# A change to a kernel

A Trainium2 kernel in raw Bass. Each change is traced through the code before it is run; then its result is given, and at the end why.

## The inputs

From the reference program:

~~~python
kernel_name = 'mk_prb_d1_jaxref_r4_9857e3'
_drawn_inputs = setup_inputs
def setup_inputs(seed: int=0):
    np.random.seed(seed)
    _w = jnp.asarray
    def _L0_attn_setup():
        import jax, jax.numpy as jnp
        import numpy as np
        import math
        DIM, NHEAD, WINDOW = (256, 16, 128)
        DK = DIM // NHEAD
        key = jax.random.key(seed)
        k1, k2, k3 = jax.random.split(key, 3)
        x = jax.random.normal(k1, (4, 512, DIM), dtype=jnp.float32)
        w_qkv = jax.random.normal(k2, (3 * DIM, DIM), dtype=jnp.float32) * (1.0 / math.sqrt(DIM))
        w_proj = jax.random.normal(k3, (DIM, DIM), dtype=jnp.float32) * (1.0 / math.sqrt(DIM))
        return {'x': x, 'w_qkv': w_qkv, 'w_proj': w_proj}
    _L0_attn_in = _L0_attn_setup()
    def _L0_ffn_setup():
        import jax, jax.numpy as jnp
        import numpy as np
        B, S, H, I, E, K = (2, 128, 256, 128, 64, 8)
        key = jax.random.key(seed)
        ks = jax.random.split(key, 8)
        return {'hidden_states': jax.random.normal(ks[0], (B, S, H), dtype=jnp.float32), 'router_w': jax.random.normal(ks[1], (H, E), dtype=jnp.float32) * 0.02, 'shared_gate_w': jax.random.normal(ks[2], (H, I), dtype=jnp.float32) * 0.02, 'shared_up_w': jax.random.normal(ks[3], (H, I), dtype=jnp.float32) * 0.02, 'shared_down_w': jax.random.normal(ks[4], (I, H), dtype=jnp.float32) * 0.02, 'expert_gate_k': jax.random.normal(ks[5], (E, H, I), dtype=jnp.float32) * 0.02, 'expert_up_k': jax.random.normal(ks[6], (E, H, I), dtype=jnp.float32) * 0.02, 'expert_down_k': jax.random.normal(ks[7], (E, I, H), dtype=jnp.float32) * 0.02}
    _L0_ffn_in = _L0_ffn_setup()
    _d = {'L0_attn_x': _L0_attn_in['x'], 'L0_attn_w_qkv': _L0_attn_in['w_qkv'], 'L0_attn_w_proj': _L0_attn_in['w_proj'], 'L0_ffn_router_w': _L0_ffn_in['router_w'], 'L0_ffn_shared_gate_w': _L0_ffn_in['shared_gate_w'], 'L0_ffn_shared_up_w': _L0_ffn_in['shared_up_w'], 'L0_ffn_shared_down_w': _L0_ffn_in['shared_down_w'], 'L0_ffn_expert_gate_k': _L0_ffn_in['expert_gate_k'], 'L0_ffn_expert_up_k': _L0_ffn_in['expert_up_k'], 'L0_ffn_expert_down_k': _L0_ffn_in['expert_down_k']}
    _x0 = _d['L0_attn_x']
    _d['L0_attn_x'] = jax.random.normal(jax.random.fold_in(jax.random.key(seed), 1), (4, 1024, 256), dtype=_x0.dtype)
    del _x0
    return _d
def setup_inputs(seed=0):
    import zlib
    import numpy as np
    out = dict(_drawn_inputs(seed))
    spreads = {}
    factors = {'L0_ffn_router_w': 8.0,
     'L0_ffn_shared_gate_w': 4.846,
     'L0_ffn_shared_up_w': 4.784,
     'L0_ffn_shared_down_w': 4.809,
     'L0_ffn_expert_gate_k': 8.0,
     'L0_ffn_expert_up_k': 8.0,
     'L0_ffn_expert_down_k': 8.0}
    for name, (base, spread) in spreads.items():
        noise = np.random.default_rng([zlib.crc32(name.encode()), seed]).standard_normal(out[name].shape)
        drawn = base * np.exp(spread * noise) if base else spread * noise
        out[name] = jnp.asarray(drawn.astype(out[name].dtype))
    for name, factor in factors.items():
        out[name] = (out[name] * factor).astype(out[name].dtype)
    return out
~~~

## The kernel

This version passes the check below. Parts that the changes do not touch are left out, as marked.

~~~python
from contextlib import ExitStack
from itertools import count
import numpy as np
import concourse.bass as bass
from concourse import mybir
F32 = mybir.dt.float32
BF16 = mybir.dt.bfloat16
F16 = mybir.dt.float16
I32 = mybir.dt.int32
ALU = mybir.AluOpType
ACT = mybir.ActivationFunctionType
AX = mybir.AxisListType
P = 128
B, T, D = 4, 1024, 256
NTOK = B * T
NTILE = NTOK // P
NH, DK = 16, 16
TT = T // P
NE, K, I = 64, 8, 128
# ... lines 20 to 22 left out
CH = 512
NCH = NTOK // CH
TPC = CH // P
# ... lines 26 to 29 left out
NU = B * NH
HG = 4
NG = NU // HG
NB_ROUTED = (NTOK * K) // P + NE
W_COL = D
ROW = D + NE
# ... lines 36 to 44 stand in the diff
E_F, AT_F, LOAD_F = range(3)
NFIELD = 3
NEW_BIT, PLACE_BIT = 7, 8
class Chain:
    def __init__(self, engine, semaphore, base=0):
        self.engine, self.semaphore, self.base, self.n = engine, semaphore, base, 0
    def done(self, instruction):
        instruction.then_inc(self.semaphore, 1)
        self.n += 1
    def wait(self):
        self.engine.wait_ge(self.semaphore, self.base + self.n)
# ... lines 56 to 62 stand in the diff
    def sem(name):
        return ctx.enter_context(nc.semaphore(name))
    wqk = sb("wqk", [P, 2, 2 * D])
    wvr = sb("wvr", [P, 2, D + NE])
    xin = sb("xin", [P, 2, TPC, D])
    xn = sb("xn", [P, 2, TPC, D])
    xT = sb("xT", [P, 2, 2, CH])
# ... lines 70 to 77 left out
    weights = sb("weights", [P, TPC, NE])
    best = sb("best", [P, TPC, K])
    rsum = sb("rsum", [P, 2, 2, TPC])
    consts_in, weights_in = sem("consts_in"), sem("weights_in")
    x_in = [sem("x_in0"), sem("x_in1")]
    consts_ready = sem("consts_ready")
    dve_a, dve_b, dve_c = sem("dve_a"), sem("dve_b"), sem("dve_c")
# ... lines 85 to 91 stand in the diff
    parts_free, rows_free = sem("parts_free"), sem("rows_free")
    vr_ready, vr_free = sem("vr_ready"), sem("vr_free")
    chosen_ready, share_ready, count_ready, count_read = (
        sem("chosen_ready"), sem("share_ready"), sem("count_ready"), sem("count_read"))
    weights_ready, rows_ready = sem("weights_ready"), sem("rows_ready")
# ... lines 97 to 102 left out
    with nc.Block() as block:
        @block.sync
        def _(sp):
            def load(c, j):
                sp.dma_start(xin[:, j, :, :], x[bass.ds(c * TPC, TPC), :, :].rearrange("n p c -> p n c")
                             ).then_inc(x_in[j], 16)
# ... lines 109 to 115 left out
            def step(c, b, j, last):
# ... lines 117 to 119 left out
                for o in range(4):
                    sp.wait_ge(lo_ready, c * 4 + o + 3)
                    for k in range(2):
                        at = bass.ds(b * (D // (HG * DK)) + (o % 2) * 2 + k, 1)
                        mine = parts[k * HG * DK:(k + 1) * HG * DK, j, o, :, :]
# ... lines 125 to 132 left out
                sp.sem_inc(parts_free, 1)
                sp.wait_ge(rows_out[j], b * 16 + 16)
                sp.sem_inc(rows_free, 1)
            chunks(sp, step)
        @block.scalar
        def _(act):
# ... lines 139 to 144 stand in the diff
                    act.wait_ge(vr_ready, c * 4 + t + 1)
                    nc.scalar.copy(v_sb[:, bass.ds(b * NH, NH), j * TPC + t, :],
                                   banks[4 + t % 2][:, 0:D].rearrange("p (h d) -> p h d", h=NH))
                    nc.scalar.activation(ex[:, j, t, :], banks[4 + t % 2][:, D:D + NE], ACT.Exp, scale=-1.0
                                         ).then_inc(vr_free, 1)
                act.wait_ge(parts_free, c + 1)
                for o in range(5):
# ... lines 152 to 155 left out
                    if o > 0:
                        act.wait_ge(rest_ready, c * 4 + o + 2)
                        nc.scalar.copy(parts[:, j, o - 1, 1, :], rest[:, (o - 1) % 2, :]).then_inc(mid_ready, 1)
# ... lines 159 to 164 left out
        def _(pool):
            pool.sem_inc(lo_ready, 2)
            pool.sem_inc(xn_copied, 2)
            def step(c, b, j, last):
# ... lines 169 to 186 left out
        def _(dve):
# ... lines 188 to 258 left out
            def count(c):
                dve.wait_ge(count_ready, c + 1)
                dve.wait_ge(dve_c, c + 1)
                nc.vector.tensor_tensor(slot[:, bass.ds(c * TPC, TPC), :],
                                        banks[6][:, 0:TPC * NE].rearrange("p (t e) -> p t e", t=TPC),
                                        base[:, bass.ds(c, 1), :].to_broadcast([P, TPC, NE]), ALU.add)
                nc.vector.tensor_tensor(base[:, bass.ds(c + 1, 1), :], base[:, bass.ds(c, 1), :],
                                        banks[7][:, 0:NE].unsqueeze(1), ALU.add).then_inc(dve_c, 1)
                dve.sem_inc(count_read, 1)
            def step(c, b, j, last):
                if not last:
                    normalise(c + 1, b + j, 1 - j)
                for o in range(2):
                    leave(c, j, o)
                count(c)
                leave(c, j, 2)
                chain = Chain(dve, dve_b, c * (4 + 2 * TPC))
                affinities(chain, c, j)
                leave(c, j, 3)
                if not (isinstance(c, int) and c >= NCH - 2):
                    variances(c + 2, b + 1, j)
                choose(chain, c, j)
# ... lines 281 to 295 left out
        def _(pe):
# ... lines 297 to 303 left out
            def count(c):
                pe.wait_ge(chosen_ready, c + 2)
                pe.wait_ge(count_read, c + 1)
                def tiles(n):
                    return chosen[:, bass.ds(c * TPC, n), :].rearrange("p n e -> p (n e)")
                nc.tensor.matmul(banks[6][:, 0:TPC * NE], before, tiles(TPC), start=True, stop=False,
                                 skip_group_check=True)
# ... lines 311 to 318 left out
            def step(c, b, j, last):
                pe.wait_ge(xT_ready, c + 1)
                for t in range(TPC):
                    pe.wait_ge(vr_free, c * 4 + t + 1)
                    for h in range(2):
                        done = nc.tensor.matmul(banks[4 + t % 2][:, 0:D + NE], xT[:, j, h, t * P:(t + 1) * P],
                                                wvr[:, h, :], start=(h == 0), stop=(h == 1))
                    done.then_inc(vr_ready, 1)
                for o in range(4):
# ... lines 328 to 333 stand in the diff
                        done = nc.tensor.matmul(banks[2 + o % 2][:, :], wqk[:, h, o * P:(o + 1) * P],
                                                xT[:, j, h, :], start=(h == 0), stop=(h == 1))
                    done.then_inc(qk_ready, 1)
            pe.sem_inc(turned, 1)
            pe.sem_inc(count_read, 1)
            pe.wait_ge(consts_ready, 1)
            transposes(0, 0)
            pe.wait_ge(consts_ready, 4)
# ... lines 342 to 355 stand in the diff
    top8 = sb("top8", [P, NTILE, K])
    cols = sb("cols", [P, 6, MB])
# ... lines 358 to 382 stand in the diff
            chain.wait()
            nblk, ends, some, one = (blk[:, k, :] for k in range(4))
            starts = nblk
            chain.done(nc.vector.tensor_copy(nblk, blk_i[:, :]))
            chain.done(nc.vector.memset(one, 1.0))
            chain.wait()
            chain.done(nc.vector.tensor_tensor_scan(ends, one, nblk, 0.0, ALU.mult, ALU.add))
            chain.done(nc.vector.tensor_scalar(some, nblk, 0.0, None, ALU.is_gt))
            chain.wait()
            chain.done(nc.vector.tensor_tensor(starts, ends, nblk, ALU.subtract))
            chain.wait()
            chain.done(nc.vector.tensor_scalar(starts, starts, float(P), 1.0, ALU.mult, ALU.add))
            chain.wait()
# ... lines 396 to 454 stand in the diff
            chain.wait()
            chain.done(nc.vector.tensor_tensor(upper[:, :], upper[:, :], nums[0], ALU.add))
# ... lines 457 to 484 stand in the diff
        return ctx.enter_context(nc.semaphore(name))
# ... lines 486 to 559 stand in the diff
        @block.gpsimd
        def _(pool):
            def step(i, q):
                if not first(i) or q > 1:
                    pool.wait_ge(act_ready, i * (2 * XR) + (q - 1) * XR)
                    pool.sem_inc(tick, 1)
                nc.gpsimd.tensor_copy(idx_ring[:, q, :], slot_ids[:, bass.ds(i * (2 * XR) + q * XR, XR)]
                                      ).then_inc(idx_ready, 1)
                pool.wait_ge(idx_ready, i * 2 + q + 1)
                for r in range(XR):
                    if not first(i) or q > 0:
                        pool.wait_ge(act_ready, i * (2 * XR) + (q * XR + r - XR + 1))
                        pool.sem_inc(tick, 1)
                    nc.gpsimd.indirect_dma_start(
                        out=xb[:, r, :], out_offset=None, in_=rows_d,
                        in_offset=bass.IndirectOffsetOnAxis(ap=idx_ring[:, q, r:r + 1], axis=0)
                    ).then_inc(x_in[r], 16)
            for q in range(2):
                step(0, q)
# ... lines 579 to 588 stand in the diff
                pe.wait_ge(x_in[r % XR], i * 16 + 16 * (r // XR + 1))
                if not first(i) or r > 1:
                    pe.wait_ge(xT_ready, i * XR + (r - 1))
                for h in range(2):
                    last = nc.tensor.transpose(banks[PX + r % 2][:, h * P:(h + 1) * P],
# ... lines 594 to 608 stand in the diff
                nc.tensor.transpose(banks[PA + r % 2][:, 0:P], a_sb[:, r % 2, :], ident[:, :]).then_inc(pa_ready, 1)
            def down(i, r, at):
# ... lines 611 to 640 stand in the diff
            def copy_x(i, r):
                if not first(i) or r > 1:
                    act.wait_ge(gu_ready, i * XR + (r - 1))
                act.wait_ge(px_ready, i * XR + r + 1)
                nc.scalar.copy(xT[:, r % 2, :, :].rearrange("p h q -> p (h q)"), banks[PX + r % 2][:, 0:D]
                               ).then_inc(xT_ready, 1)
            def silu(i, r):
                if not first(i) or r > 1:
                    act.wait_ge(act_ready, i * XR + (r - 1))
                act.wait_ge(gu_ready, i * XR + r + 1)
                nc.scalar.activation(gate[:, r % 2, :], banks[GU + r % 2][:, 0:I], ACT.Silu).then_inc(gate_ready, 1)
            def step(i):
                for r in range(XR):
                    if exists(i, r + 3):
                        copy_x(i, r + 3)
                    if exists(i, r + 2):
                        silu(i, r + 2)
# ... lines 658 to 663 left out
        @block.vector
        def _(dve):
            def product(i, r, e):
# ... lines 667 to 714 stand in the diff
    ident, cb, v_sb, idx8, banks, res = (keep[name] for name in ("ident", "cb", "v_sb", "idx8", "banks", "res"))
    ident_b, mask_prev, mask_next = (cb[:, k * P:(k + 1) * P] for k in (0, 3, 4))
    both_masks = cb[:, 3 * P:5 * P]
    def sb(name, shape, dt=F32):
        return ctx.enter_context(nc.sbuf_tensor(name, shape, dt))
    def sem(name):
        return ctx.enter_context(nc.semaphore(name))
    def sems(name, n):
        return [sem(f"{name}{i}") for i in range(n)]
    LA = TT
    HT = TT // 2
# ... lines 726 to 751 left out
    idx_ready, pool_tick, y_in, y_summed, y_added = (
        sem("idx_ready"), sem("pool_tick"), sems("y_in", 2), sem("y_summed"), sem("y_added"))
# ... lines 754 to 776 left out
    with nc.Block() as block:
        @block.sync
        def _(sp):
            def load(g, q, half):
                here = slice(half * HTOK, (half + 1) * HTOK)
                sp.dma_start(qk[0:KS, q, 0, :, here],
                             q_d[bass.ds(g, 1), :, :, :, here].rearrange("g n d h t -> (g n d) h t")
                             ).then_inc(qk_in[q][half], 16)
                for first, n, part in K_RUNS:
                    sp.dma_start(qk[first * DK:(first + n) * DK, q, 1, :, here],
                                 k_d[bass.ds(g, 1), part:part + n, :, :, here].rearrange("g n d h t -> (g n d) h t")
                                 ).then_inc(qk_in[q][half], 16)
# ... lines 789 to 1065 left out
def merge(nc, ctx, keep, onorm, w_proj, out):
    ident, banks, res = (keep[name] for name in ("ident", "banks", "res"))
    def sb(name, shape, dt=F32):
        return ctx.enter_context(nc.sbuf_tensor(name, shape, dt))
    def sem(name):
        return ctx.enter_context(nc.semaphore(name))
    wp = sb("wp", [P, 2, D])
    oT2 = sb("oT2", [P, 2, 2, P])
    wp_in, turned, turned_read, proj_ready, proj_read, stored = (
        sem("wp_in"), sem("turned_o"), sem("turned_read"), sem("proj_ready"), sem("proj_read"), sem("stored"))
    heads = onorm.rearrange("p t (b g) c -> p t b (g c)", b=B)
    with nc.Block() as block:
        @block.sync
        def _(sp):
            sp.dma_start(wp[:, :, :], w_proj).then_inc(wp_in, 16)
            for n in range(NTILE):
                sp.wait_ge(proj_read, n + 1)
                sp.dma_start(out[n, :, :], res[:, n, :]).then_inc(stored, 16)
            sp.wait_ge(stored, 16 * NTILE)
        @block.tensor
        def _(pe):
            def turn(n):
                if n > 1:
                    pe.wait_ge(turned_read, n - 1)
                for h in range(2):
                    last = nc.tensor.transpose(banks[n % 2][:, h * P:(h + 1) * P],
# ... lines 1092 to 1096 left out
            for n in range(NTILE):
# ... lines 1098 to 1102 left out
                for h in range(2):
                    last = nc.tensor.matmul(banks[2 + n % 2][:, 0:D], oT2[:, n % 2, h, :], wp[:, h, :],
# ... lines 1105 to 1107 left out
        def _(act):
            for n in range(NTILE):
                if n > 1:
                    act.wait_ge(proj_ready, n - 1)
                act.wait_ge(turned, n + 1)
                nc.scalar.copy(oT2[:, n % 2, :, :].rearrange("p h q -> p (h q)"), banks[n % 2][:, 0:D]
                               ).then_inc(turned_read, 1)
        @block.vector
        def _(dve):
            for n in range(NTILE):
                dve.wait_ge(proj_ready, n + 1)
                nc.vector.tensor_tensor(res[:, n, :], banks[2 + n % 2][:, 0:D], res[:, n, :], ALU.add
                                        ).then_inc(proj_read, 1)
def build(nc, x, w_qk, w_vr, w_proj, w_exp, c_f32, out):
    with ExitStack() as ctx:
        def sb(name, shape, dt=F32):
            return ctx.enter_context(nc.sbuf_tensor(name, shape, dt))
        def dram(name, shape, dt=F32):
            return nc.dram_tensor(name, shape, dt, kind="Internal").ap()
        psum = ctx.enter_context(nc.psum_tensor("psum", [P, 8, 512], F32))
        keep = {
# ... lines 1129 to 1133 left out
            "psum": psum, "banks": [psum[:, i, :] for i in range(8)],
            "w_sh": sb("w_sh", [P, WCOLS]),
            "ident": sb("ident", [P, P]), "cb": sb("consts_bf16", [P, 5 * P], BF16),
            "v_sb": sb("v_sb", [P, NU, TT, DK]),
# ... lines 1138 to 1158 stand in the diff
            merge(nc, inner, keep, onorm, w_proj, out)
def constants():
    r, c = np.arange(P)[:, None], np.arange(P)[None, :]
# ... lines 1162 to 1168 stand in the diff
    f[:, 6 * P:6 * P + MB] = r + P * np.arange(MB)[None, :]
    f[:, 6 * P + MB:6 * P + 2 * MB] = f[:, 6 * P:6 * P + MB] - 1
    f[:, IOTA:IOTA + NB_ROUTED] = np.arange(NB_ROUTED)[None, :]
    tile = np.arange(NTILE)[None, :]
# ... lines 1173 to 1202 left out
~~~

## The check

Each version is built for the chip and then run in the instruction-level simulator with its race detector on. The run must end, and the outputs must be finite and agree with the reference within bounds. A version can fail by a data race, a semaphore race, a deadlock, NaN or inf, wrong values, a read of memory that it has not written, or a refusal by the build. The simulator fills memory that was never written with NaN and refuses most reads of bytes that still belong to an earlier tile.

## Change 1, to the kernel above

~~~diff
--- before.py
+++ after.py
@@ -36,9 +36,11 @@
 WCOLS = 2 * 2 * I + D
 XR = 16
 WR = 8
+AHEAD = 6
 YR = 4
 MB = 3
 HIGH = NTOK // 2 - 1
+MINE = float(1 << 20)
 IOTA = 6 * P + 2 * MB
 VALUE = IOTA + NB_ROUTED
 NCONST = VALUE + NTILE
@@ -56,7 +58,7 @@
 def project(nc, ctx, x, w_qk, w_vr, c_f32, keep):
     q_d, k_d, rows_d = keep["q_d"], keep["k_d"], keep["rows_d"]
     ident, cb, v_sb, banks = keep["ident"], keep["cb"], keep["v_sb"], keep["banks"]
-    consts, chosen, base, slot, iota = keep["routing"]
+    consts, chosen, base, slot, iota, xT_all = keep["routing"]
     before, ones_b = cb[:, P:2 * P], cb[:, 2 * P:3 * P]
     def sb(name, shape, dt=F32):
         return ctx.enter_context(nc.sbuf_tensor(name, shape, dt))
@@ -85,7 +87,7 @@
     VN = 22
     tick = sem("project_tick")
     xn_ready = sem("xn_ready")
-    xn_copied, turned, xT_ready = sem("xn_copied"), sem("turned"), sem("xT_ready")
+    xn_copied, turned, xT_ready, xT_kept = sem("xn_copied"), sem("turned"), sem("xT_ready"), sem("xT_kept")
     qk_ready, hi_ready, rest_ready, mid_ready, lo_ready = (
         sem("qk_ready"), sem("hi_ready"), sem("rest_ready"), sem("mid_ready"), sem("lo_ready"))
     parts_out, rows_out = [sem("parts_out0"), sem("parts_out1")], [sem("rows_out0"), sem("rows_out1")]
@@ -139,6 +141,8 @@
             def copy_xT(c, j):
                 act.wait_ge(turned, c + 2)
                 nc.scalar.copy(xT[:, j, :, :], keep["psum"][:, 0:2, :]).then_inc(xT_ready, 1)
+                at = bass.ds(c * CH, CH) if not isinstance(c, int) else slice(c * CH, (c + 1) * CH)
+                nc.scalar.copy(xT_all[:, :, at], keep["psum"][:, 0:2, :]).then_inc(xT_kept, 1)
             def step(c, b, j, last):
                 act.wait_ge(chosen_ready, c + 1)
                 for t in range(TPC):
@@ -328,6 +332,7 @@
                     if o == 2:
                         count(c)
                     if o == 2 and not last:
+                        pe.wait_ge(xT_kept, c + 1)
                         transposes(c + 1, 1 - j)
                     pe.wait_ge(rest_ready, c * 4 + o + 1)
                     for h in range(2):
@@ -342,14 +347,27 @@
             pe.wait_ge(weights_in, 32)
             chunks(pe, step)
             count(NCH)
-def route(nc, ctx, keep):
+def load_weights(sp, keep, w_exp, n, load):
+    expert = (load & ((1 << NEW_BIT) - 1)).with_bounds(min_val=0, max_val=NE - 1)
+    place = (load >> PLACE_BIT).with_bounds(min_val=0, max_val=WR - 1)
+    sp.dma_start(keep["wb"][:, bass.ds(place * WCOLS, WCOLS)],
+                 w_exp[bass.ds(expert, 1), :, :].rearrange("e p n -> p (e n)"),
+                 cond=(load >> NEW_BIT) & 1).then_inc(keep["w_in"][n % WR], 16)
+def fields(engine, keep, n, at, f, most):
+    regs = [engine.alloc_register(f"field{f}_{next(keep['number'])}") for k in range(n)]
+    engine.load(regs, keep["meta"][0:1, f, bass.ds(at, n)])
+    return [bass.RuntimeValue.of_register_unchecked(reg, min_val=0, max_val=most) for reg in regs]
+def route(nc, ctx, keep, x, w_exp):
     meta_d = keep["meta_d"]
-    consts, chosen, base, slot, iota = keep["routing"]
+    consts, chosen, base, slot, iota, xT_all = keep["routing"]
     meta, idx8, slot_ids, banks = keep["meta"], keep["idx8"], keep["slot_ids"], keep["banks"]
+    ident, res, w_sh = keep["ident"], keep["res"], keep["w_sh"]
     def sb(name, shape, dt=F32):
         return ctx.enter_context(nc.sbuf_tensor(name, shape, dt))
     def sem(name):
         return ctx.enter_context(nc.semaphore(name))
+    HB = 3
+    LANES_V = 2
     blk = sb("blk", [P, 4, NE])
     blk_i = sb("blk_i", [P, NE], I32)
     junk = sb("junk", [P, NE])
@@ -358,25 +376,44 @@
     meta_c = sb("meta_c", [P, NFIELD, MB], I32)
     place_i = sb("place_i", [P, 2, NTILE * K], I32)
     place = sb("place", [P, 2, NTILE * K])
-    hot_l = sb("hot_l", [P, 2, K, P], F16)
-    hot_b = sb("hot_b", [P, 2, K, NB_ROUTED], F16)
+    hot_l = sb("hot_l", [P, HB, K, P], F16)
+    hot_b = sb("hot_b", [P, HB, K, NB_ROUTED], F16)
     upper = sb("upper", [P, NB_ROUTED])
+    gate = sb("gate_s", [P, 2, CH])
+    aT = sb("aT_s", [P, 2, CH])
     value = consts[:, VALUE:VALUE + NTILE]
     dve_r, meta_ready, meta_out, meta_in = sem("dve_r"), sem("meta_ready"), sem("meta_out"), sem("meta_in")
-    hot_ready, hot_used, tokens_ready = sem("hot_ready"), sem("hot_used"), sem("tokens_ready")
-    HALF = NTILE // 2
+    place_ready, lanes_ready, blocks_ready, hot_used, tokens_ready = (
+        sem("place_ready"), sem("lanes_ready"), sem("blocks_ready"), sem("hot_used"), sem("tokens_ready"))
+    shared_in, res_in, gu_ready, gate_ready, act_ready, y_ready, y_taken, tick = (
+        sem("shared_in"), sem("res_in"), sem("gu_ready_s"), sem("gate_ready_s"), sem("act_ready_s"),
+        sem("y_ready_s"), sem("y_taken_s"), sem("route_tick"))
+    G, U, Y = 2, 4, 6
     with nc.Block() as block:
         @block.sync
         def _(sp):
+            sp.dma_start(w_sh[:, :], w_exp[NE, :, :]).then_inc(shared_in, 16)
+            for part in range(4):
+                tiles = slice(part * (NTILE // 4), (part + 1) * (NTILE // 4))
+                sp.dma_start(res[:, tiles, :], x[tiles, :, :].rearrange("n p c -> p n c")).then_inc(res_in, 16)
             sp.wait_ge(meta_ready, 1)
             sp.dma_start(meta_d.rearrange("f (c p) -> p f c", p=P), meta_c[:, :, :],
                          allow_slow_non_contiguous=True).then_inc(meta_out, 16)
             sp.wait_ge(meta_out, 16)
             sp.dma_start(meta[:, :, :], meta_d.unsqueeze(0)).then_inc(meta_in, 16)
             sp.wait_ge(meta_in, 16)
+            load = fields(sp, keep, AHEAD, 0, LOAD_F, (WR << PLACE_BIT) - 1)
+            for r in range(AHEAD):
+                load_weights(sp, keep, w_exp, r, load[r])
         @block.vector
         def _(dve):
             chain = Chain(dve, dve_r)
+            def product(c):
+                dve.wait_ge(gate_ready, c + 1)
+                if c > 1:
+                    dve.wait_ge(y_ready, (c - 1) * 2)
+                nc.vector.tensor_tensor(aT[:, c % 2, :], gate[:, c % 2, :], banks[U + c % 2], ALU.mult
+                                        ).then_inc(act_ready, 1)
             chain.done(nc.vector.tensor_scalar(blk_i[:, :], base[:, NCH + 1, :], float(P - 1), None, ALU.add))
             chain.wait()
             chain.done(nc.vector.tensor_scalar(blk_i[:, :], blk_i[:, :], 7, None, ALU.logical_shift_right))
@@ -396,59 +433,64 @@
             mine = slot[:, TPC:, :]
             chain.done(nc.vector.tensor_tensor(mine, mine, starts.unsqueeze(1).to_broadcast([P, NTILE, NE]), ALU.add))
             chain.wait()
-            chain.done(nc.vector.tensor_tensor(mine, mine, chosen[:, TPC:, :], ALU.mult))
-            chain.wait()
             for n in range(NTILE):
                 chain.done(nc.vector.max(top8[:, n, :], slot[:, TPC + n, :]))
             chain.wait()
-            chain.done(nc.vector.tensor_scalar(idx8[:, :, :], top8[:, :, :], -1.0, None, ALU.add))
+            chain.done(nc.vector.tensor_scalar(idx8[:, :, :], top8[:, :, :], -(MINE + 1.0), None, ALU.add))
             chain.wait()
             flat = idx8.rearrange("p n k -> p (n k)")
             chain.done(nc.vector.tensor_scalar(place_i[:, 0, :], flat, P - 1, None, ALU.bitwise_and))
             chain.done(nc.vector.tensor_scalar(place_i[:, 1, :], flat, 7, None, ALU.logical_shift_right))
             chain.wait()
             chain.done(nc.vector.tensor_copy(place[:, :, :], place_i[:, :, :]))
-            for c in range(MB):
-                for f, of, col in ((0, one, c), (1, some, c), (2, some, MB + c)):
-                    chain.done(nc.vector.scalar_tensor_tensor(
-                        junk[:, :], ends, consts[:, 6 * P + col:6 * P + col + 1], of, ALU.is_le, ALU.mult,
-                        accum_out=cols[:, f, c:c + 1]))
-                    chain.wait()
-            chain.done(nc.vector.tensor_copy(meta_c[:, AT_F, :], cols[:, 1, :]))
-            chain.done(nc.vector.tensor_scalar(cols[:, 4, :], cols[:, 0, :], float(NE), None, ALU.is_lt))
-            chain.done(nc.vector.tensor_tensor(cols[:, 3, :], cols[:, 1, :], cols[:, 2, :], ALU.subtract))
-            chain.wait()
-            chain.done(nc.vector.memset(cols[0:1, 3, 0:1], 1.0))
-            chain.done(nc.vector.tensor_scalar(meta_c[:, AT_F, :], meta_c[:, AT_F, :], WR - 1, None,
-                                               ALU.bitwise_and))
-            chain.done(nc.vector.tensor_scalar(cols[:, 0, :], cols[:, 0, :], float(NE - 1), None, ALU.min))
-            chain.wait()
-            chain.done(nc.vector.tensor_tensor(cols[:, 3, :], cols[:, 3, :], cols[:, 4, :], ALU.mult))
-            chain.done(nc.vector.tensor_copy(meta_c[:, E_F, :], cols[:, 0, :]))
-            chain.done(nc.vector.tensor_scalar(cols[:, 5, :], meta_c[:, AT_F, :], float(1 << PLACE_BIT), None,
-                                               ALU.mult))
-            chain.wait()
-            chain.done(nc.vector.tensor_scalar(meta_c[:, AT_F, :], meta_c[:, AT_F, :], WCOLS, None, ALU.mult))
-            chain.done(nc.vector.scalar_tensor_tensor(cols[:, 3, :], cols[:, 3, :], float(1 << NEW_BIT),
-                                                      cols[:, 0, :], ALU.mult, ALU.add))
-            chain.wait()
-            chain.done(nc.vector.tensor_tensor(meta_c[:, LOAD_F, :], cols[:, 3, :], cols[:, 5, :], ALU.add))
-            chain.wait()
-            dve.sem_inc(meta_ready, 1)
-            def hots(i, first):
-                for h in range(2):
-                    if not first:
-                        dve.wait_ge(hot_used, i * 2 + (h - 1))
-                    n = i * 2 + h
-                    for k in range(K):
-                        nc.vector.tensor_scalar(hot_l[:, h, k, :], iota[:, 0:P], place[:, 0, bass.ds(n * K + k, 1)],
-                                                value[:, bass.ds(n, 1)], ALU.is_equal, ALU.mult)
-                        last = nc.vector.tensor_scalar(hot_b[:, h, k, :], iota[:, :],
-                                                       place[:, 1, bass.ds(n * K + k, 1)], None, ALU.is_equal)
-                    last.then_inc(hot_ready, 1)
-            hots(0, True)
-            with dve.Fori(1, HALF) as i:
-                hots(i, False)
+            chain.wait()
+            dve.sem_inc(place_ready, 1)
+            for c in range(2):
+                product(c)
+            def table():
+                for c in range(MB):
+                    for f, of, col in ((0, one, c), (1, some, c), (2, some, MB + c)):
+                        chain.done(nc.vector.scalar_tensor_tensor(
+                            junk[:, :], ends, consts[:, 6 * P + col:6 * P + col + 1], of, ALU.is_le, ALU.mult,
+                            accum_out=cols[:, f, c:c + 1]))
+                        chain.wait()
+                chain.done(nc.vector.tensor_copy(meta_c[:, AT_F, :], cols[:, 1, :]))
+                chain.done(nc.vector.tensor_scalar(cols[:, 4, :], cols[:, 0, :], float(NE), None, ALU.is_lt))
+                chain.done(nc.vector.tensor_tensor(cols[:, 3, :], cols[:, 1, :], cols[:, 2, :], ALU.subtract))
+                chain.wait()
+                chain.done(nc.vector.memset(cols[0:1, 3, 0:1], 1.0))
+                chain.done(nc.vector.tensor_scalar(meta_c[:, AT_F, :], meta_c[:, AT_F, :], WR - 1, None,
+                                                   ALU.bitwise_and))
+                chain.done(nc.vector.tensor_scalar(cols[:, 0, :], cols[:, 0, :], float(NE - 1), None, ALU.min))
+                chain.wait()
+                chain.done(nc.vector.tensor_tensor(cols[:, 3, :], cols[:, 3, :], cols[:, 4, :], ALU.mult))
+                chain.done(nc.vector.tensor_copy(meta_c[:, E_F, :], cols[:, 0, :]))
+                chain.done(nc.vector.tensor_scalar(cols[:, 5, :], meta_c[:, AT_F, :], float(1 << PLACE_BIT), None,
+                                                   ALU.mult))
+                chain.wait()
+                chain.done(nc.vector.tensor_scalar(meta_c[:, AT_F, :], meta_c[:, AT_F, :], WCOLS, None, ALU.mult))
+                chain.done(nc.vector.scalar_tensor_tensor(cols[:, 3, :], cols[:, 3, :], float(1 << NEW_BIT),
+                                                          cols[:, 0, :], ALU.mult, ALU.add))
+                chain.wait()
+                chain.done(nc.vector.tensor_tensor(meta_c[:, LOAD_F, :], cols[:, 3, :], cols[:, 5, :], ALU.add))
+                chain.wait()
+                dve.sem_inc(meta_ready, 1)
+            for n in range(NTILE):
+                c, t = divmod(n, TPC)
+                if n >= HB:
+                    dve.wait_ge(hot_used, n - HB + 1)
+                for k in range(K):
+                    if k < LANES_V:
+                        nc.vector.tensor_scalar(hot_l[:, n % HB, k, :], iota[:, 0:P],
+                                                place[:, 0, n * K + k:n * K + k + 1], value[:, n:n + 1],
+                                                ALU.is_equal, ALU.mult)
+                    last = nc.vector.tensor_scalar(hot_b[:, n % HB, k, :], iota[:, :],
+                                                   place[:, 1, n * K + k:n * K + k + 1], None, ALU.is_equal)
+                last.then_inc(blocks_ready, 1)
+                if t == 2 and 1 <= c < NCH - 1:
+                    product(c + 1)
+                if n == TPC - 1:
+                    table()
             dve.wait_ge(tokens_ready, 1)
             nums = [banks[k][:, 0:NB_ROUTED] for k in range(2)]
             chain.done(nc.vector.tensor_scalar(upper[:, :], nums[1], 0.5, float(HIGH), ALU.is_gt, ALU.mult))
@@ -457,28 +499,89 @@
             chain.wait()
             chain.done(nc.vector.tensor_tensor(slot_ids[:, :], upper[:, :], nums[1], ALU.add))
             chain.wait()
+        @block.gpsimd
+        def _(pool):
+            pool.wait_ge(place_ready, 1)
+            for n in range(NTILE):
+                if n >= HB:
+                    pool.wait_ge(hot_used, n - HB + 1)
+                    pool.sem_inc(tick, 1)
+                for k in range(LANES_V, K):
+                    last = nc.gpsimd.tensor_scalar(hot_l[:, n % HB, k, :], iota[:, 0:P],
+                                                   place[:, 0, n * K + k:n * K + k + 1], value[:, n:n + 1],
+                                                   ALU.is_equal, ALU.mult)
+                last.then_inc(lanes_ready, 1)
+        @block.scalar
+        def _(act):
+            def silu(c):
+                act.wait_ge(gu_ready, c + 1)
+                if c > 1:
+                    act.wait_ge(act_ready, c - 1)
+                nc.scalar.activation(gate[:, c % 2, :], banks[G + c % 2], ACT.Silu).then_inc(gate_ready, 1)
+            def take(c):
+                for h in range(2):
+                    n = c * TPC + 2 * h
+                    act.wait_ge(y_ready, c * 2 + h + 1)
+                    nc.scalar.copy(res[:, n:n + 2, :].rearrange("p n c -> p (n c)"), banks[Y + h]
+                                   ).then_inc(y_taken, 1)
+            silu(0)
+            silu(1)
+            for c in range(NCH):
+                if c + 2 < NCH:
+                    take(c)
+                    silu(c + 2)
+                else:
+                    take(c)
         @block.tensor
         def _(pe):
-            def tiles(i, bank, first, last):
+            def gate_up(c):
+                if c > 1:
+                    pe.wait_ge(act_ready, c - 1)
+                for bank, w in ((G, 0), (U, I)):
+                    for h in range(2):
+                        last = nc.tensor.matmul(banks[bank + c % 2], w_sh[:, h * 2 * I + w:h * 2 * I + w + I],
+                                                xT_all[:, h, c * CH:(c + 1) * CH], start=(h == 0), stop=(h == 1))
+                last.then_inc(gu_ready, 1)
+            def down(c):
+                pe.wait_ge(act_ready, c + 1)
                 for h in range(2):
-                    pe.wait_ge(hot_ready, i * 2 + h + 1)
+                    if c > 0:
+                        pe.wait_ge(y_taken, (c - 1) * 2 + h + 1)
+                    for t in (2 * h, 2 * h + 1):
+                        out = banks[Y + h][:, (t % 2) * D:(t % 2 + 1) * D]
+                        nc.tensor.matmul(out, aT[:, c % 2, t * P:(t + 1) * P], w_sh[:, 4 * I:4 * I + D],
+                                         start=True, stop=False)
+                        last = nc.tensor.matmul(out, ident[:, :], res[:, c * TPC + t, :], start=False, stop=True)
+                    last.then_inc(y_ready, 1)
+            def hots(c):
+                bank = c * 2 // NCH
+                for t in range(TPC):
+                    n = c * TPC + t
+                    pe.wait_ge(blocks_ready, n + 1)
+                    pe.wait_ge(lanes_ready, n + 1)
                     for k in range(K):
-                        done = nc.tensor.matmul(banks[bank][:, 0:NB_ROUTED], hot_l[:, h, k, :], hot_b[:, h, k, :],
-                                                start=(first and h == 0 and k == 0),
-                                                stop=(last and h == 1 and k == K - 1), skip_group_check=True)
+                        done = nc.tensor.matmul(banks[bank][:, 0:NB_ROUTED], hot_l[:, n % HB, k, :],
+                                                hot_b[:, n % HB, k, :],
+                                                start=(n % (NTILE // 2) == 0 and k == 0),
+                                                stop=(n % (NTILE // 2) == NTILE // 2 - 1 and k == K - 1),
+                                                skip_group_check=True)
                     done.then_inc(hot_used, 1)
-            for bank in range(2):
-                at = bank * HALF // 2
-                tiles(at, bank, True, False)
-                with pe.Fori(at + 1, at + HALF // 2 - 1) as i:
-                    tiles(i, bank, False, False)
-                tiles(at + HALF // 2 - 1, bank, False, True)
+            pe.wait_ge(shared_in, 16)
+            gate_up(0)
+            gate_up(1)
+            pe.wait_ge(res_in, 16 * 4)
+            down(0)
+            for c in range(NCH):
+                hots(c)
+                if c + 2 < NCH:
+                    gate_up(c + 2)
+                if c + 1 < NCH:
+                    down(c + 1)
             pe.wait_ge(hot_used, NTILE)
             pe.sem_inc(tokens_ready, 1)
-def experts(nc, ctx, keep, x, w_exp):
+def experts(nc, ctx, keep, w_exp):
     rows_d, y_d = keep["rows_d"], keep["y_d"]
-    ident, meta, slot_ids, banks, res, w_sh = (
-        keep[name] for name in ("ident", "meta", "slot_ids", "banks", "res", "w_sh"))
+    ident, slot_ids, banks, wb = (keep[name] for name in ("ident", "slot_ids", "banks", "wb"))
     def sb(name, shape, dt=F32):
         return ctx.enter_context(nc.sbuf_tensor(name, shape, dt))
     def sem(name):
@@ -486,74 +589,47 @@
     def sems(name, n):
         return [sem(f"{name}{i}") for i in range(n)]
     xb = sb("xb", [P, XR, ROW])
-    wb = sb("wb", [P, WR * WCOLS])
     idx_ring = sb("idx_ring_x", [P, 2, XR], I32)
     xT = sb("xTe", [P, 2, 2, P])
     gate = sb("gate", [P, 2, I])
     a_sb = sb("a_sb", [P, 2, I])
     aT = sb("aT", [P, 2, P])
     ys = sb("ys", [P, YR, D])
-    x_in, w_in, y_out = sems("xb_in", XR), sems("wb_in", WR), sems("y_out", YR)
-    res_in, shared_in, idx_ready = sem("res_in"), sem("shared_in"), sem("idx_ready_x")
+    x_in, w_in, y_out = sems("xb_in", XR), keep["w_in"], sems("y_out", YR)
+    idx_ready = sem("idx_ready_x")
     px_ready, xT_ready, gu_ready, gate_ready, act_ready = (
         sem("px_ready"), sem("xTe_ready"), sem("gu_ready"), sem("gate_ready"), sem("act_ready"))
     pa_ready, aT_ready, y_ready, ys_ready = sem("pa_ready"), sem("aT_ready"), sem("y_ready"), sem("ys_ready")
     tick = sem("tick")
     PX, GU, PA, Y = 0, 2, 4, 6
     LAST = NB_ROUTED // XR - 1
-    NSTEP = (NB_ROUTED + NTILE) // XR
-    AHEAD = 6
-    assert NB_ROUTED % XR == 0 and LAST > 1 and LAST % 2 == 1
-    number = count()
-    def fields(engine, n, i, r, f, most):
-        regs = [engine.alloc_register(f"field{f}_{next(number)}") for k in range(n)]
-        engine.load(regs, meta[0:1, f, bass.ds(i * XR + r, n)])
-        return [bass.RuntimeValue.of_register_unchecked(reg, min_val=0, max_val=most) for reg in regs]
+    assert NB_ROUTED % XR == 0 and LAST > 1 and LAST % 2 == 1 and MB * P >= NB_ROUTED + 3
     def first(i):
         return isinstance(i, int) and i == 0
     def exists(i, r):
-        return not isinstance(i, int) or i * XR + r < NB_ROUTED + NTILE
-    def shared(i, r):
-        return isinstance(i, int) and i * XR + r >= NB_ROUTED
-    def routed(i, r):
-        return not shared(i, r)
+        return not isinstance(i, int) or i * XR + r < NB_ROUTED
     def every(engine, step):
         step(0)
-        with engine.Fori(1, LAST) as i:
+        with engine.Fori(1, LAST - 1) as i:
             step(i)
-        for i in range(LAST, NSTEP):
-            step(i)
+        step(LAST)
     with nc.Block() as block:
         @block.sync
         def _(sp):
-            def load_weights(i, r, load):
+            def weights(i, r, load):
                 if not first(i) or r >= WR:
                     sp.wait_ge(y_ready, i * XR + (r - WR + 1))
-                expert = (load & ((1 << NEW_BIT) - 1)).with_bounds(min_val=0, max_val=NE - 1)
-                place = (load >> PLACE_BIT).with_bounds(min_val=0, max_val=WR - 1)
-                sp.dma_start(wb[:, bass.ds(place * WCOLS, WCOLS)],
-                             w_exp[bass.ds(expert, 1), :, :].rearrange("e p n -> p (e n)"),
-                             cond=(load >> NEW_BIT) & 1).then_inc(w_in[r % WR], 16)
+                load_weights(sp, keep, w_exp, r, load)
             def store(i, r):
                 sp.wait_ge(ys_ready, i * XR + r + 1)
                 sp.dma_start(y_d[bass.ds(i * (XR * P) + r * P, P), :], ys[:, r % YR, :]).then_inc(y_out[r % YR], 16)
             def step(i):
                 for r in range(XR):
-                    if r % 8 == 0 and not shared(i, r + AHEAD):
-                        n = 8 if not shared(i, r + AHEAD + 7) else NB_ROUTED - (i * XR + r + AHEAD)
-                        load = fields(sp, n, i, r + AHEAD, LOAD_F, (WR << PLACE_BIT) - 1)
-                    if not shared(i, r + AHEAD):
-                        load_weights(i, r + AHEAD, load[r % 8])
-                    if routed(i, r):
-                        store(i, r)
-            load = fields(sp, AHEAD, 0, 0, LOAD_F, (WR << PLACE_BIT) - 1)
-            for r in range(AHEAD):
-                load_weights(0, r, load[r])
-            sp.dma_start(w_sh[:, :], w_exp[NE, :, :]).then_inc(shared_in, 16)
-            for part in range(4):
-                n = NTILE // 4
-                sp.dma_start(res[:, part * n:(part + 1) * n, :],
-                             x[part * n:(part + 1) * n, :, :].rearrange("n p c -> p n c")).then_inc(res_in, 16)
+                    if r % 8 == 0:
+                        load = fields(sp, keep, 8, i * XR + (r + AHEAD), LOAD_F, (WR << PLACE_BIT) - 1)
+                    if exists(i, r + AHEAD):
+                        weights(i, r + AHEAD, load[r % 8])
+                    store(i, r)
             every(sp, step)
             for r in range(YR):
                 sp.wait_ge(y_out[r], 16 * (NB_ROUTED // YR))
@@ -579,10 +655,6 @@
             with pool.Fori(1, (LAST + 1) // 2) as i:
                 for q in range(2):
                     step(i, q)
-            for n in range(NTILE):
-                pool.wait_ge(act_ready, NB_ROUTED + n - XR + 1)
-                pool.sem_inc(tick, 1)
-                pool.dma_start(xb[:, n % XR, :], rows_d[n * P:(n + 1) * P, :]).then_inc(x_in[n % XR], 16)
         @block.tensor
         def _(pe):
             def turn_x(i, r):
@@ -594,15 +666,11 @@
                                                xb[:, r % XR, h * P:(h + 1) * P], ident[:, :])
                 last.then_inc(px_ready, 1)
             def gate_up(i, r, at):
-                if routed(i, r):
-                    pe.wait_ge(w_in[r % WR], i * (16 * XR // WR) + 16 * (r // WR + 1))
-                elif i * XR + r == NB_ROUTED:
-                    pe.wait_ge(shared_in, 16)
+                pe.wait_ge(w_in[r % WR], i * (16 * XR // WR) + 16 * (r // WR + 1))
                 pe.wait_ge(xT_ready, i * XR + r + 1)
                 for h in range(2):
-                    w = wb[:, bass.ds(at + h * 2 * I, 2 * I)] if routed(i, r) else w_sh[:, h * 2 * I:(h + 1) * 2 * I]
-                    last = nc.tensor.matmul(banks[GU + r % 2][:, 0:2 * I], xT[:, r % 2, h, :], w,
-                                            start=(h == 0), stop=(h == 1))
+                    last = nc.tensor.matmul(banks[GU + r % 2][:, 0:2 * I], xT[:, r % 2, h, :],
+                                            wb[:, bass.ds(at + h * 2 * I, 2 * I)], start=(h == 0), stop=(h == 1))
                 last.then_inc(gu_ready, 1)
             def turn_a(i, r):
                 pe.wait_ge(act_ready, i * XR + r + 1)
@@ -611,30 +679,27 @@
                 if not first(i) or r > 1:
                     pe.wait_ge(ys_ready, i * XR + (r - 1))
                 pe.wait_ge(aT_ready, i * XR + r + 1)
-                w = wb[:, bass.ds(at + 4 * I, D)] if routed(i, r) else w_sh[:, 4 * I:4 * I + D]
-                nc.tensor.matmul(banks[Y + r % 2][:, 0:D], aT[:, r % 2, :], w, start=True, stop=True
-                                 ).then_inc(y_ready, 1)
+                nc.tensor.matmul(banks[Y + r % 2][:, 0:D], aT[:, r % 2, :], wb[:, bass.ds(at + 4 * I, D)],
+                                 start=True, stop=True).then_inc(y_ready, 1)
             def step(i):
-                at = [None] * 10
+                at = fields(pe, keep, XR + 3, i * XR, AT_F, (WR - 1) * WCOLS)
                 for r in range(XR):
-                    k = r % 8
-                    if k == 0 and routed(i, r):
-                        at = fields(pe, 10 if routed(i, r + 9) else 8, i, r, AT_F, (WR - 1) * WCOLS)
-                        at = at + [None] * (10 - len(at))
-                    if exists(i, r + 3):
-                        turn_x(i, r + 3)
-                    if exists(i, r + 2):
-                        gate_up(i, r + 2, at[k + 2])
                     if exists(i, r + 1):
                         turn_a(i, r + 1)
-                    down(i, r, at[k])
-            at = fields(pe, 2, 0, 0, AT_F, (WR - 1) * WCOLS)
+                    down(i, r, at[r])
+                    if exists(i, r + 4):
+                        turn_x(i, r + 4)
+                    if exists(i, r + 3):
+                        gate_up(i, r + 3, at[r + 3])
+            at = fields(pe, keep, 3, 0, AT_F, (WR - 1) * WCOLS)
             turn_x(0, 0)
             turn_x(0, 1)
             gate_up(0, 0, at[0])
             turn_x(0, 2)
             gate_up(0, 1, at[1])
             turn_a(0, 0)
+            turn_x(0, 3)
+            gate_up(0, 2, at[2])
             every(pe, step)
         @block.scalar
         def _(act):
@@ -667,48 +732,33 @@
                 dve.wait_ge(gate_ready, i * XR + r + 1)
                 if not first(i) or r > 1:
                     dve.wait_ge(pa_ready, i * XR + (r - 1))
-                up = banks[GU + r % 2][:, I:2 * I]
-                if routed(i, r):
-                    nc.vector.scalar_tensor_tensor(a_sb[:, r % 2, :], gate[:, r % 2, :],
-                                                   xb[:, r % XR, bass.ds(e + W_COL, 1)], up, ALU.mult, ALU.mult
-                                                   ).then_inc(act_ready, 1)
-                else:
-                    nc.vector.tensor_tensor(a_sb[:, r % 2, :], gate[:, r % 2, :], up, ALU.mult
-                                            ).then_inc(act_ready, 1)
+                nc.vector.scalar_tensor_tensor(a_sb[:, r % 2, :], gate[:, r % 2, :],
+                                               xb[:, r % XR, bass.ds(e + W_COL, 1)], banks[GU + r % 2][:, I:2 * I],
+                                               ALU.mult, ALU.mult).then_inc(act_ready, 1)
             def copy_a(i, r):
                 if not first(i) or r > 1:
                     dve.wait_ge(y_ready, i * XR + (r - 1))
                 dve.wait_ge(pa_ready, i * XR + r + 1)
                 nc.vector.tensor_copy(aT[:, r % 2, :], banks[PA + r % 2][:, 0:P]).then_inc(aT_ready, 1)
             def take_y(i, r):
-                y = banks[Y + r % 2][:, 0:D]
-                if shared(i, r):
-                    n = i * XR + r - NB_ROUTED
-                    if n == 0:
-                        dve.wait_ge(res_in, 16 * 4)
-                    dve.wait_ge(y_ready, i * XR + r + 1)
-                    nc.vector.tensor_tensor(res[:, n, :], res[:, n, :], y, ALU.add).then_inc(ys_ready, 1)
-                    return
                 if not first(i) or r >= YR:
                     dve.wait_ge(y_out[r % YR], i * (16 * XR // YR) + 16 * (r // YR))
                 dve.wait_ge(y_ready, i * XR + r + 1)
-                nc.vector.tensor_copy(ys[:, r % YR, :], y).then_inc(ys_ready, 1)
+                nc.vector.tensor_copy(ys[:, r % YR, :], banks[Y + r % 2][:, 0:D]).then_inc(ys_ready, 1)
             def step(i):
-                e = [None] * 10
+                e = fields(dve, keep, XR, i * XR + 3, E_F, NE - 1)
                 for r in range(XR):
-                    k = r % 8
-                    if k == 0 and routed(i, r):
-                        e = fields(dve, 10 if routed(i, r + 9) else 8, i, r, E_F, NE - 1)
-                        e = e + [None] * (10 - len(e))
-                    if exists(i, r + 1):
-                        copy_a(i, r + 1)
+                    take_y(i, r)
                     if exists(i, r + 2):
-                        product(i, r + 2, e[k + 2])
-                    take_y(i, r)
-            e = fields(dve, 2, 0, 0, E_F, NE - 1)
+                        copy_a(i, r + 2)
+                    if exists(i, r + 3):
+                        product(i, r + 3, e[r])
+            e = fields(dve, keep, 3, 0, E_F, NE - 1)
             product(0, 0, e[0])
             product(0, 1, e[1])
             copy_a(0, 0)
+            product(0, 2, e[2])
+            copy_a(0, 1)
             every(dve, step)
 def attend(nc, ctx, keep, onorm):
     q_d, k_d, y_d = keep["q_d"], keep["k_d"], keep["y_d"]
@@ -1138,21 +1188,25 @@
             "meta": sb("block_table_row", [1, NFIELD, MB * P], I32),
             "idx8": sb("slots_of_tokens", [P, NTILE, K], I32),
             "slot_ids": sb("tokens_of_slots", [P, NB_ROUTED], I32),
+            "res": sb("res", [P, NTILE, D]),
+            "w_in": [ctx.enter_context(nc.semaphore(f"wb_in{i}")) for i in range(WR)],
+            "number": count(),
         }
+        big = sb("xT_all_or_onorm", [P, 2, NTOK])[:, :, :]
         with ExitStack() as routing:
             def rt(name, shape, dt=F32):
                 return routing.enter_context(nc.sbuf_tensor(name, shape, dt))
             keep["routing"] = (rt("consts_f32", [P, NCONST]), rt("chosen", [P, TPC + NTILE, NE], BF16),
                                rt("base", [P, NCH + 2, NE]), rt("slot", [P, TPC + NTILE, NE]),
-                               rt("iota", [P, NB_ROUTED], F16))
+                               rt("iota", [P, NB_ROUTED], F16), big)
             with ExitStack() as inner:
                 project(nc, inner, x, w_qk, w_vr, c_f32, keep)
+            keep["wb"] = rt("wb", [P, WR * WCOLS])
             with ExitStack() as inner:
-                route(nc, inner, keep)
-        keep["res"] = sb("res", [P, NTILE, D])
-        with ExitStack() as inner:
-            experts(nc, inner, keep, x, w_exp)
-        onorm = sb("onorm", [P, TT, NG, HG * DK])
+                route(nc, inner, keep, x, w_exp)
+            with ExitStack() as inner:
+                experts(nc, inner, keep, w_exp)
+        onorm = big.rearrange("p h n -> p (h n)").rearrange("p (t g c) -> p t g c", t=TT, g=NG)
         with ExitStack() as inner:
             attend(nc, inner, keep, onorm)
         with ExitStack() as inner:
@@ -1162,7 +1216,7 @@
     f = np.zeros((P, NCONST), np.float32)
     f[:, 0:P] = r == c
     f[:, P:2 * P] = r == c
-    f[:, 2 * P:3 * P] = r < c
+    f[:, 2 * P:3 * P] = (r < c) + MINE * (r == c)
     f[:, 3 * P:4 * P] = 1.0
     f[:, 4 * P:5 * P] = np.where(r > c, NEG, 0.0)
     f[:, 5 * P:6 * P] = np.where(c > r, NEG, 0.0)
~~~

### Trace

1. The diff in order, without judgement.
 - Constants: `AHEAD`, `MINE` = 2^20 at module level.
 - `project`: `xT_all` joins the routing tuple; semaphore `xT_kept`; ACT copies banks 0-1 a second time; PE waits on `xT_kept` before `transposes(c + 1, 1 - j)`.
 - `load_weights` and `fields` become module functions using `keep["wb"]`, `keep["w_in"]`, `keep["meta"]`, `keep["number"]`.
 - `route`: loads `w_sh` and `res`, preloads six weight blocks; three `hot_*` slots; lanes shared with GpSimd; the shared expert runs on banks 2-7; the multiply by `chosen` goes.
 - `experts`: shared-expert branches go; PE and DVE are reordered; the loop in `every` has new bounds.
 - `build`: `res`, `w_in`, `number`, `big`, `wb` move; `onorm` becomes a view of `big`. `constants`: `MINE` on the diagonal of `before`.

2. `project`. The first ACT copy increments `xT_ready`, the second `xT_kept`, once per chunk. PE waits `xT_kept >= c + 1` before overwriting banks 0-1 for chunk c+1. For c=0 that is 1, met by chunk 0's second copy; for the last transposes (c=6) it is 7. Shapes are [P,2,512] on both sides. `xT_all` columns c*512 to c*512+511 are written for c=0..7, all 4096. Closed by `pe.wait_ge(xT_kept, c + 1)`.

3. `MINE`. Can a token's eight chosen slots still be picked? `f[:, 2 * P:3 * P]` becomes `before` = `cb[:, P:2 * P]`, with 2^20 exact in bf16. The matmul adds 2^20 to a chosen (token, expert). Positions stay below 320*128 = 40960, so unchosen values lie below 2^20 and sums below 2^24. `max` returns the eight chosen, and `-(MINE + 1.0)` removes both the marker and the 1 in `starts`. The remaining matmuls of `count` are left out, so any other use of `before` cannot be checked.

4. Space in `route`, in bytes. Keep: 3072+512+1280+32768+4608+1024+1280+32768+32768 = 110080. Routing: 4504+4608+2560+9216+640 = 21528, plus `wb` 24576, gives 156184. Route tensors add about 37.7 KB, near 194 KB against the roughly 208 KiB usable that the Trainium skill's SBUF page gives. `project` has no `wb` but has left-out tensors, so its total cannot be formed. It grows by 64 KiB, which leaves some risk.

5. `route`, the hot slots. Writers of n wait `hot_used >= n - HB + 1`; n=3 needs 1, n=31 needs 29. PE waits `blocks_ready` and `lanes_ready >= n + 1` before reading slot n%3. GpSimd touches only SBUF (`iota`, `place`, `value`, `hot_l`), and `place_ready` follows `chain.wait()`. Bank 0 takes n=0..15, bank 1 takes 16..31, each with one `start`. Closed.

6. `route`, the shared expert. Does it cycle? PE: `gate_up(0)`, `gate_up(1)`, `down(0)`, `hots(0)`, `gate_up(2)`, `down(1)`, `hots(1)`. DVE: products 0 and 1, n=0..3, `table()`, n=4..6, `product(2)`, which needs `gate_ready` 3 and `y_ready` 2. `silu(2)` follows `take(0)` and `gate_up(2)`, both before `hots(1)`. At the end `product(7)` comes at n=26, its `gate_up(7)` precedes `hots(6)`, and `down(7)` follows `hots(6)`. No cycle.
 Reuse: `gate_up(c)` waits `act_ready >= c - 1`, covering banks G and U; `product(c)` waits `y_ready >= (c-1)*2`, covering `aT`; `silu(c)` waits `act_ready >= c - 1`, covering `gate`; `down` waits `y_taken` per bank.
 Two groups share bank 6 or 7, but the first is complete before the second's `start=True`. By the PSUM page, `first_mm` clears bits and not data, so the first group's sums stay. `res` is read by PE before `y_ready` lets ACT rewrite it. Closed.

7. Preloaded weights. Blocks 0..5 increment `w_in[0..5]`, which live in `keep`; `experts` starts at block 6. `gate_up(i, r)` waits `i*32 + 16*(r//8 + 1)`. The table reads reach 304+19 = 323 on PE and 304+14+8 = 326 on SP, both within 384. Closed.

8. `experts`, reordered pipeline, first trips. PE prologue issues `turn_x` 0..3, `gate_up` 0..2, `turn_a(0)`. DVE prologue: products 0, 1, `copy_a(0)`, `product(2)`, `copy_a(1)`. PE step r=0: `turn_a(1)` needs `act_ready` 2, `down(0)` needs `aT_ready` 1, `turn_x(4)` needs `xT_ready` 3, `gate_up(3)` needs `xT_ready` 4.
 ACT's step gives `copy_x(3)` on `px_ready` 4 and `silu(2)` on `gu_ready` 3, both met from the PE prologue. ACT's prologue is left out; the printed step implies copies 0..2 and silus 0..1 before it.
 Does `gate_up(r+3)` overwrite a GU bank still being read? `turn_a(r+1)` before it waits `act_ready >= r + 2`, so `product(r+1)` is done. PA: `down(r-1)` earlier waited on `copy_a(r-1)` before `turn_a(r+1)`. Closed for the steady state.

9. The loop in `every`: `step(0)`, `engine.Fori(1, LAST - 1)`, `step(LAST)`, with LAST = 320/16 - 1 = 19. Is the end exclusive or inclusive? Passing loops decide. The old DVE loop `dve.Fori(1, HALF)` with HALF=16 used `n = i * 2 + h` over 32 tiles, so i=16 would address tiles 32 and 33, which do not exist. The old PE loop ended at `at + HALF // 2 - 1` and was followed by `tiles(at + HALF // 2 - 1, ...)`, which would have run twice if inclusive. The unchanged `pool.Fori(1, (LAST + 1) // 2)` = Fori(1, 10) reads `slot_ids` at i*32; i=10 would start at 320, past the end. So the end is exclusive.
 The old loop ran 1..18, followed by 19. The new one runs 1..17, followed by 19. Step 18 is run by none of SP, PE, ACT and DVE.

10. Counts at `step(19)`. After steps 0..17, `down` has run 18*16 = 288 times, so `y_ready` = 288. `product` ran 3 + 288 = 291 times, `turn_x` 4 + 288 = 292.
 - PE: `turn_a(19, 1)` waits `act_ready >= 19*16 + 2 = 306`; 291 present.
 - DVE: `take_y(19, 0)` waits `y_ready >= 305`; 288 present. It precedes any further `product`.
 - ACT: `copy_x(19, 3)` waits `px_ready >= 308`; 292 present.
 - SP: `weights(19, 6)` waits `y_ready >= 304 + 6 - 8 + 1 = 303`; 288 present.
 GpSimd increments only `x_in`, `idx_ready` and `tick`, none of which these waits use. No engine can move.

11. After the finding: `big` is 2*4096*4 = 32768 bytes, equal to 8*16*64*4 for `onorm`, and its last reader as `xT_all` is in `route`. `res` is written there and read by `merge`. Nothing further.

12. Weighing. The skipped step 18 stops PE, DVE, ACT and SP on every schedule, before any output store. The space in `project` is only possible, and would show as a build refusal. The forecast is a hang inside `experts` at the last step.

Verdict before the run: it deadlocks (chance of passing: 3 in 100).

### Result

The version deadlocked.

~~~text
DeadlockException: Deadlock detected!
simulate(): machine quiescent with 8 timeline(s) still parked — deadlock:
  Core 0: DVE waits for PE, PE waits for DVE.
  The program has branches, so an instruction said to be still to come may never run.
  Core 0: DVE is stuck at I-7058 (TensorCopy, kernel.py:742): pa_ready (Sem184) is 289 and must be >= 290. PE I-5767 (Matmult, kernel.py:677) would add 1, but PE is stuck at it; 14 more instructions would add to it.
  Core 0: PE is stuck at I-5767 (Matmult, kernel.py:677): act_ready (Sem183) is 290 and must be >= 306. DVE I-6802 (TensorScalarPtr, kernel.py:735) adds 1 on each pass of its loop, and DVE is stuck in that loop at I-7058; 28 more instructions would add to it.
  Core 0: ACT is stuck at I-6423 (EventSemaphore, just before kernel.py:710): gu_ready (Sem181) is 291 and must be >= 306. PE I-5794 (Matmult, kernel.py:672) would add 1, but comes 11 instructions after I-5767, where PE is stuck; 12 more instructions would add to it.
  Core 0: PL is stuck at I-4616 (EventSemaphore, just before kernel.py:649): act_ready (Sem183) is 290 and must be >= 291. DVE I-6802 (TensorScalarPtr, kernel.py:735) adds 1 on each pass of its loop, and DVE is stuck in that loop at I-7058; 28 more instructions would add to it.
  Core 0: SP is stuck at I-12229 (FusedRegOps, just after kernel.py:358): y_ready (Sem186) is 288 and must be >= 303. PE I-5776 (Matmult, kernel.py:682) would add 1, but comes 3 instructions after I-5767, where PE is stuck; 15 m
~~~

## Trying a fix

Steps 9 and 10 found this: pass 18 is skipped. PE at `act_ready` >= 306, against 290, and SP at `y_ready` >= 303, against 288, already stand in `step(19)`. DVE needs `pa_ready` 290 from the skipped `turn_a(18, 1)`. The message is cut.

~~~diff
--- before.py
+++ after.py
@@ -611,5 +611,5 @@
     def every(engine, step):
         step(0)
-        with engine.Fori(1, LAST - 1) as i:
+        with engine.Fori(1, LAST) as i:
             step(i)
         step(LAST)
~~~

The loop now covers 1 to 18 and `step(LAST)` is 19, so PE's next wait is `act_ready` >= 290, which is present, and its `turn_a(18, 1)` frees DVE at `pa_ready` 290. Table reads stay within 384 entries, and no space is added. The first passes already exercised the pipeline. The remaining risk lies in values, chiefly other uses of `before` in left-out lines, and in `onorm` sharing `big`, which this run never reached. Chance of passing: 90 in 100.

The patched version passed the check.

The run bears out the cause: with pass 18 restored, every wait is met, and the outputs, which depend on the `before` values and the shared `big`, agree with the reference within the bounds of the check; the patched version was not run on a chip. The patch cures the fault. It adds no ordering and gives up no part of the change. The one helper `every` covers the printed callers, and no other printed loop shows the slip.

## Why change 1 failed

The deciding rule comes from the code: `Fori` excludes its end, so a peeled last step must carry the number at which the loop ends. Before the change `Fori(1, LAST)` was followed by steps from `LAST` on, which left no gap. A chip would hang too, since these are real unsatisfiable waits, which the Trainium skill lists as a cause of hangs. This was not run on a chip.

The trace in hindsight. The forecast was right. Step 9 decided it, with the exclusive end and the missing step 18. Step 10 has two errors of detail, both about DVE. "291 present" should be 290, because the last `product` of pass 17 is never reached. "`take_y(19, 0)` waits `y_ready >= 305`" is not where DVE stops: it parks earlier, at `copy_a(17, 17)`. For ACT it names the right call and true counts, but leaves out that `copy_x(19, 3)` first waits on `gu_ready` >= 306, against 291, and that wait is the one that holds ACT.

Step 3 left the remaining `count` matmuls open, step 4 could not total `project`, and step 8 inferred ACT's left-out prologue. The patched version passes with those parts unchanged, which settles all three for the check.

To carry over. When a peeled loop's tail is rewritten, establish from other loops in the kernel whether the end is exclusive and list the iterations run. Then compare each engine's semaphore counts at the first peeled step, including the prefetches still pending in the last loop pass.
